# A change to a kernel

A Trainium2 kernel in raw Bass. Each change is traced through the code before it is run; then its result is given, and at the end why.

## The inputs

From the reference program:

~~~python
kernel_name = 'mk_prb_d2_jaxref_r4_e8b04a'
~~~

The reference program's inputs, by name, type and shape:

~~~text
L0_attn_x: float32 [16, 512, 256]
L0_attn_W_qkv: float32 [768, 256]
L0_ffn_w_gate: float32 [704, 256]
L0_ffn_w_up: float32 [704, 256]
L0_ffn_w_down: float32 [256, 704]
L1_attn_Wq: float32 [256, 256]
L1_attn_Wk: float32 [256, 256]
L1_attn_Wv: float32 [256, 256]
L1_ffn_Wq: float32 [256, 256]
L1_ffn_routers: float32 [255, 256]
L1_ffn_leaf_keys: float32 [256, 256]
L1_ffn_leaf_values: float32 [256, 256]
L1_ffn_Wout_w: float32 [256, 256]
L1_ffn_Wout_b: float32 [256]
~~~

## The kernel

This version passes the check below. Parts that the changes do not touch are left out, as marked.

~~~python
import numpy as np
import concourse.bass as bass
from concourse import mybir
from contextlib import ExitStack
F32, F32R, BF16, U32 = mybir.dt.float32, mybir.dt.float32r, mybir.dt.bfloat16, mybir.dt.uint32
ACT, ALU, AX = mybir.ActivationFunctionType, mybir.AluOpType, mybir.AxisListType
P = 128
NBATCH, SEQ, C = 16, 512, 256
T = SEQ // P
CB = C // P
FF = 704
FC = FF // 2
FB = 6
BLK = 16
H, D = 16, 16
HG = 4
NG = H // HG
LEAVES, DEPTH = 256, 8
# ... lines 19 to 22 left out
UNITS = H * T
Q_PART = (0, 0, 1, 1, 0, 2)
K_PART = (0, 1, 0, 1, 2, 0)
KDATA = len(Q_PART) * D
# ... lines 27 to 34 stand in the diff
    20: [("gu", 2)], 21: [("gu", 3)], 22: [("h_scale", 1)], 23: [("PT", 3)], 24: [("hT", 0), ("h_magic", 1), ("PV0", 3)],
    26: [("gu", 4), ("D", 0)], 27: [("gu", 5), ("ln1_stats", 0)], 28: [("h_scale", 2), ("ln1_apply", 0)],
    30: [("hT", 1), ("h_magic", 2)], 32: [("gu", 6), ("D", 1)], 33: [("gu", 7), ("ln1_stats", 1)],
# ... lines 38 to 52 stand in the diff
    "D": [("D", "V")], "xn1T": [("xn1T", "AV")], "QK": [("QK", "A")], "V1": [("V1", "A")], "gate": [("gate", "A")],
    "leafT": [("leafT", "A")], "out": [("out", "V")],
}
NBANK = 3
BANK, FILL_NO, ACT_NO = {}, {}, {}
FILLS, ACT_FIRSTS = [0] * NBANK, [0] * NBANK
for _pos in sorted(DENSE):
    for _step, _i in DENSE[_pos]:
        for _name, _readers in FILLINGS.get(_step, ()):
            _k = len(BANK) % NBANK
            BANK[_name, _i] = _k
            FILLS[_k] += 1
            FILL_NO[_name, _i] = FILLS[_k]
# ... lines 66 to 71 stand in the diff
        eng.wait_ge(sem, v)
def wait_apart(eng, passed, *waits):
    for sem, b, per_batch, k in waits:
        v = b * per_batch + k
        if not isinstance(v, int) or v > 0:
            eng.wait_ge(sem, v)
            eng.sem_inc(passed, 1)
def program(nc, x_in, w_qkv0, w_gate, w_up, w_down, wq1, wk1, wv1, wqf, routers, leaf_values, wout, wout_b,
            cos_in, sin_in, sign_in, out):
    ctx = ExitStack()
    with ctx:
        def sb(name, shape, dt=F32):
            return ctx.enter_context(nc.sbuf_tensor(name, shape, dt))
        def sem(name):
            return ctx.enter_context(nc.semaphore(name))
        ident = sb("ident", [P, P])
# ... lines 88 to 91 left out
        bias = sb("bias", [P, C])
        A0 = sb("A0", [P, 2, CB, C], F32R)
        Wv0 = sb("Wv0", [P, 2, CB, C], F32R)
        Wgu = sb("Wgu", [P, 2, CB, 2 * FF], F32R)
        Wd = sb("Wd", [P, FB, C])
        Wqk = sb("Wqk", [P, 2, CB, 4 * P], F32R)
        Wv1 = sb("Wv1", [P, 2, CB, C], F32R)
        GW = sb("GW", [P, 2, CB, LEAVES], F32R)
        LV = sb("LV", [P, 2, C])
        x = sb("x", [P, T, C])
        y = sb("y", [P, 2, T, C])
        xn = sb("xn", [P, T, C])
        xnT = sb("xnT", [P, 2, CB, SEQ], F32R)
        v0 = sb("v0", [P, 2, T, C], F32R)
        qT = sb("qT", [P, 2, CB, SEQ], F32R)
        pq = sb("pq", [P, 4, SEQ])
        PT = sb("PT", [P, 2, T, P], F32R)
# ... lines 109 to 115 stand in the diff
        KS = sb("KS", [P, H, SEQ], BF16)
        V1 = sb("V1", [P, 2, T, H, D + 1])
        pe_buf = sb("pe_buf", [P, 2, SEQ])
        oT = sb("oT", [P, SEQ])
        stats = sb("stats", [P, 2, T, 6])
        mv = sb("mv", [P, 2, T, 2])
        veps = sb("veps", [P, 2, T])
        rstd = sb("rstd", [P, 2, T])
# ... lines 124 to 129 left out
        rsum0 = sb("rsum0", [P, T])
        negm = sb("negm", [P, 2, T, HG])
        nmr = sb("nmr", [P, 2, T, HG])
        nm = sb("nm", [P, 2, T, 3, HG], BF16)
        nmT = sb("nmT", [3 * HG, SEQ], BF16)
        rs = sb("rs", [P, T, HG])
        fo = sb("fo", [P, T, HG, D])
        qxv = hv[:, :, :].rearrange("p a n -> p (a n)")[:, 0:T * C]
        qxc = hc[:, :, :].rearrange("p a n -> p (a n)")[:, 0:T * C]
# ... lines 139 to 145 stand in the diff
        EX = [ctx.enter_context(nc.psum_tensor(f"exp{i}", [P, SEQ], F32)) for i in range(2)]
        PV = ctx.enter_context(nc.psum_tensor("pv", [P, SEQ], F32))
        every_bank = [*bank, *MX, *EX, PV]
        filled = [sem(f"filled{i}") for i in range(NBANK)]
        act_read = [sem(f"act_read{i}") for i in range(NBANK)]
        read = [sem(f"read{i}") for i in range(NBANK)]
        x_loaded, y_stored = sem("x_loaded"), sem("y_stored")
        ln_stats = [sem("ln0_stats"), sem("ln1_stats")]
# ... lines 154 to 157 left out
        QSEM = ("amax", "scale", "recip", "rscale", "norm", "mask", "magic", "add", "sub", "done")
        qx = {n: sem("qx_" + n) for n in QSEM}
        qh = {n: sem("qh_" + n) for n in QSEM}
        qw = {n: sem("qw_" + n) for n in QSEM}
        s0_max, s0_exp, s0_rsum = sem("s0_max"), sem("s0_exp"), sem("s0_rsum")
        biased, y_ready = sem("biased"), sem("y_ready")
        rope_q, rope_k = sem("rope_q"), sem("rope_k")
        part0, rest1, part1, part2 = sem("part0"), sem("rest1"), sem("part1"), sem("part2")
        leaf = sem("leaf")
        stacked = sem("stacked")
        max_filled, max_read = sem("max_filled"), sem("max_read")
        nm_split, nm_turned, nm_copied, nm_stacked = sem("nm_split"), sem("nm_turned"), sem("nm_copied"), sem("nm_stacked")
        exp_filled, exp_done, pv_done = sem("exp_filled"), sem("exp_done"), sem("pv_done")
        o_copied, o_turned, o_recip, o_read, y_done = (sem("o_copied"), sem("o_turned"), sem("o_recip"), sem("o_read"),
                                                       sem("y_done"))
        passed = [sem("sync_passed"), sem("vector_passed"), sem("gpsimd_passed")]
        w_loaded = {n: sem("ld_" + n) for n in ("att", "qk", "gu", "down", "route", "leaf", "const")}
        router_zero, iden_zero, consts = sem("router_zero"), sem("iden_zero"), sem("consts")
        pads, wfilled, wfirst, wsecond, ones_set = sem("pads"), sem("wfilled"), sem("wfirst"), sem("wsecond"), sem("ones_set")
# ... lines 177 to 186 left out
        route_raw = qs_f[:, GU * C:GU * C + 4 * C].rearrange("p (w e c) -> p w e c", w=2, e=2)
        leaf_raw = pe_buf[:, :, :].rearrange("p a n -> p (a n)").rearrange("p (w e c) -> p w e c", w=2, e=2)
# ... lines 189 to 199 stand in the diff
        out_view = out.rearrange("b (t p) c -> b p t c", p=P)
        def product(out_, lhs, rhs, first, last):
# ... lines 202 to 205 left out
        for c in range(CB):
# ... lines 207 to 230 left out
        for j in range(0, FB, 2):
            PREP.append(("plain", 2 * C, Wd[:, j:j + 2, :].rearrange("p j c -> p (j c)"), None, 1.0))
        SECONDS = []
        for k in range(len(PREP)):
# ... lines 235 to 247 stand in the diff
                wait_for(eng, read[BANK["QK", w]], b, FILLS[BANK["QK", w]], FILL_NO["QK", w])
            wait_for(eng, stacked, b - 1, 16 * STACKS * NG, 16 * STACKS * NG)
            wait_for(eng, part2, b - 1, 2, 2)
            ops.tensor_tensor(ebuf[:, i, :], even, cos[:, :], ALU.mult).then_inc(turned_by, 1)
            ops.tensor_tensor(rtmp[:, i, :], odd, sin[:, :], ALU.mult).then_inc(turned_by, 1)
            wait_for(eng, turned_by, b, 6, 2)
            ops.tensor_tensor(ebuf[:, i, :], ebuf[:, i, :], rtmp[:, i, :], ALU.subtract).then_inc(turned_by, 1)
            ops.tensor_tensor(even, even, sin[:, :], ALU.mult).then_inc(turned_by, 1)
            ops.tensor_tensor(odd, odd, cos[:, :], ALU.mult).then_inc(turned_by, 1)
# ... lines 257 to 260 left out
        def _(sp):
            sp.sem_inc(y_stored, 16)
            q0 = w_qkv0.rearrange("(w e p) c -> p w e c", w=3, e=2)
# ... lines 264 to 287 left out
            def stack(b, g):
# ... lines 289 to 293 left out
                for tens, which, q in ((QS, Q_PART, 0), (KS, K_PART, 1)):
                    for blk, part in enumerate(which):
                        for e in range(2):
                            r = blk * D + e * (D // 2)
                            sp.dma_start(tens[r:r + D // 2, HG * g:HG * g + HG, :],
                                         parts[32 * g:32 * g + 32, part, q, e, :]).then_inc(stacked, 16)
            def stack_max(b, g):
# ... lines 301 to 315 stand in the diff
                            continue
                        for g in range(NG):
                            if off == OFF_STACK[g]:
# ... lines 319 to 325 stand in the diff
                            sp.dma_start(out_view[b], y[:, (par + back) % 2, :, :]).then_inc(y_stored, 16)
            walk(sp, period)
            sp.wait_ge(y_stored, 16 * (NBATCH + 1))
        @block.tensor
        def _(pe):
# ... lines 331 to 417 left out
            def done(b, name, i):
# ... lines 419 to 421 left out
            def dense(b, step, i):
                if step in ("xnT", "xn1T", "xqT"):
# ... lines 424 to 430 left out
                    src = qxv.rearrange("p (t c) -> p t c", t=T) if step == "xqT" else xn[:, :, :]
# ... lines 432 to 434 left out
                elif step in ("v0", "V1"):
                    o = into(b, step, i)
                    src = "xnT" if step == "v0" else "xn1T"
# ... lines 438 to 537 left out
            def max_unit(b, u):
                h, t = divmod(u, T)
                if u % 16 == 0:
                    wait_for(pe, stacked, b, 16 * STACKS * NG, 16 * STACKS * (u // 16 + 1))
                wait_for(pe, max_read, b, UNITS, u - 1)
                nc.tensor.matmul(MX[u % 2][:, :], QS[0:KDATA, h, t * P:(t + 1) * P], KS[0:KDATA, h, :],
                                 start=True, stop=True).then_inc(max_filled, 1)
            def exp_unit(b, u):
                h, m = divmod(u, T)
                if u % 16 == 0:
                    wait_for(pe, nm_stacked, b, 16 * NG, 16 * (u // 16 + 1))
                wait_for(pe, exp_done, b, UNITS, u - 1)
                nc.tensor.matmul(EX[u % 2][:, :], KS[0:KALL, h, m * P:(m + 1) * P], QS[0:KALL, h, :],
                                 start=True, stop=True).then_inc(exp_filled, 1)
            def pv_unit(b, u, par):
                h, m = divmod(u, T)
                q = 32 * (h % HG)
                wait_for(pe, exp_done, b, UNITS, u + 1)
                if u % 16 == 0:
                    wait_for(pe, o_copied, b, NG, u // 16)
                nc.tensor.matmul(PV[q:q + D + 1, :], V1[:, par, m, h, :], pe_buf[:, u % 2, :],
                                 start=(m == 0), stop=(m == T - 1)).then_inc(pv_done, 1)
# ... lines 560 to 621 stand in the diff
            def wide(tens, f):
                return tens[:, f].rearrange("p c n -> p (c n)")
            act.wait_ge(w_loaded["const"], 64)
            for k, (kind, n, hi, lo, factor) in enumerate(PREP):
                act.wait_ge(wfilled, k + 1)
                src = every_bank[k % len(every_bank)][:, 0:n]
                if isinstance(factor, float) and factor == 1.0:
                    nc.scalar.activation(hi, src, ACT.Copy).then_inc(wfirst, 1)
# ... lines 630 to 640 left out
            def dense(b, par, step, i):
# ... lines 642 to 660 left out
                elif step == "gu":
                    if i == 0:
                        wait_for(act, leaf, b - 1, 2 * DEPTH - 1, 2 * DEPTH - 1)
                    elif i >= 2:
                        k = BANK["g", i - 2]
                        wait_for(act, read[k], b, FILLS[k], FILL_NO["g", i - 2])
# ... lines 667 to 672 stand in the diff
                elif step == "QK":
                    o = take(b, step, i)
                    out_of(b, step, i, pq[:, i, :], o[:, :])
                elif step == "V1":
                    o = take(b, step, i)
                    for k in range(2):
                        ins = nc.scalar.activation(V1[:, par, 2 * i + k, :, 0:D],
                                                   o[:, k * C:(k + 1) * C].rearrange("p (h d) -> p h d", h=H), ACT.Copy)
                        if k == 1:
                            ins.then_inc(read[BANK[step, i]], 1)
                elif step == "gate":
                    o = take(b, step, i)
                    if i == 0:
                        wait_for(act, qh["magic"], b, T, T)
                        wait_for(act, qh["done"], b, T, T)
                    nc.scalar.activation(gth[:, 2 * i:2 * i + 2, :].rearrange("p t n -> p (t n)"), o[:, :], ACT.Tanh,
                                         scale=0.5).then_inc(read[BANK[step, i]], 1)
# ... lines 690 to 704 stand in the diff
                    nc.scalar.activation(parts[:, 1, i, 1, :], pq[:, 2 * i, :], ACT.Copy).then_inc(part1, 1)
            def exp_unit(b, u):
                wait_for(act, exp_filled, b, UNITS, u + 1)
                wait_for(act, pv_done, b, UNITS, u - 1)
                nc.scalar.activation(pe_buf[:, u % 2, :], EX[u % 2][:, :], ACT.Exp, scale=D ** -0.5).then_inc(exp_done, 1)
            def copy_out(b, g):
                wait_for(act, pv_done, b, UNITS, 16 * (g + 1))
                wait_for(act, o_turned, b, NG, g)
                nc.scalar.activation(oT[:, :], PV[:, :], ACT.Copy).then_inc(o_copied, 1)
# ... lines 714 to 721 stand in the diff
                            continue
                        b, off = p - back, pos + back * POSITIONS
                        u = off - OFF_EXP
                        for g in range(NG):
                            if u == 16 * (g + 1):
                                copy_out(b, g)
                        if 0 <= u < UNITS:
                            exp_unit(b, u)
# ... lines 730 to 738 stand in the diff
            nc.vector.memset(V1[:, :, :, :, D:D + 1], 1.0).then_inc(consts, 1)
            nc.vector.memset(PV[:, :], 0.0).then_inc(consts, 1)
            def quantize_front(src, dst_amax, dst_scl, dst_rcp, s, n_done, div, inv):
                nc.vector.tensor_reduce(dst_amax, src, AX.X, ALU.max, apply_absolute_value=True).then_inc(s["amax"], 1)
                n_done("amax")
                nc.vector.tensor_scalar(dst_scl, dst_amax, 1.0 / div, SMALL, ALU.mult, ALU.max).then_inc(s["scale"], 1)
# ... lines 745 to 764 left out
            for k, (kind, n, hi, lo, factor) in enumerate(PREP):
                if kind == "pair":
                    dve.wait_ge(wfirst, k + 1)
                    nc.vector.scalar_tensor_tensor(lo, every_bank[k % len(every_bank)][:, 0:n], factor, hi.bitcast(F32),
                                                   ALU.mult, ALU.subtract).then_inc(wsecond, 1)
            def take(b, name, i):
# ... lines 771 to 773 left out
                else:
                    wait_for(dve, filled[k], b, FILLS[k], FILL_NO[name, i])
                return bank[k]
            def lo_of(b, name, i, tens, n):
                o = take(b, name, i)
                nc.vector.tensor_tensor(tens(1), o[:, 0:n], tens(0).bitcast(F32), ALU.subtract).then_inc(read[BANK[name, i]], 1)
            def ln_stat(b, L, t):
                nc.vector.bn_stats(stats[:, L, t, :], x[:, t, :]).then_inc(ln_stats[L], 1)
            def ln_agg(b, L, t):
                wait_apart(dve, passed[1], (ln_stats[L], b, T, t + 1))
                nc.vector.bn_aggr(mv[:, L, t, :], stats[:, L, t, :]).then_inc(ln_aggr[L], 1)
            def ln_apply(b, L, t):
                wait_for(dve, ln_rstd[L], b, 1 if L == 0 else T, 1 if L == 0 else t + 1)
                nc.vector.tensor_scalar(xn[:, t, :], x[:, t, :], mv[:, L, t, 0:1], rstd[:, L, t:t + 1],
                                        ALU.subtract, ALU.mult).then_inc(ln_done[L], 1)
            def dense(b, par, step, i):
                if step == "ln0_stats":
                    wait_for(dve, x_loaded, b, 16, 16)
                    for t in range(T):
                        ln_stat(b, 0, t)
# ... lines 794 to 801 stand in the diff
                    wait_for(dve, ln_done[0], b, T, T)
                    quantize_front(xn[:, :, :].rearrange("p t (k b) -> p (t k) b", b=BLK), amax_x[:, :], scl_x[:, :], rcp_x[:, :],
                                   qx, lambda n: wait_for(dve, qx[n], b, 1, 1), 6.0, BELOW1)
                elif step == "qx_magic":
                    wait_for(dve, qx["norm"], b, 1, 1)
                    wait_for(dve, leaf, b - 1, 2 * DEPTH - 1, 2 * DEPTH - 1)
                    quantize_magic(qxv, qxc, qx, lambda n: wait_for(dve, qx[n], b, 1, 1))
                elif step in ("xnT", "xn1T"):
# ... lines 810 to 817 left out
                elif step == "PT":
                    lo_of(b, step, i, lambda f: PT[:, f, :, :].rearrange("p m n -> p (m n)"), SEQ)
                elif step == "PV0":
                    wait_for(dve, read[BANK["S0", i]], b, FILLS[BANK["S0", i]], FILL_NO["S0", i])
                    nc.vector.reciprocal(rsum0[:, i:i + 1], sum0[:, i:i + 1]).then_inc(s0_rsum, 1)
                    wait_for(dve, s0_rsum, b, T, i + 1)
                    o = take(b, step, i)
                    nc.vector.scalar_tensor_tensor(x[:, i, :], o[:, 0:C], rsum0[:, i:i + 1], x[:, i, :], ALU.mult,
                                                   ALU.add).then_inc(read[BANK[step, i]], 1)
                elif step == "gu":
                    t, ch = divmod(i, 2)
                    o = take(b, "g", i)
                    if i == 0:
                        wait_for(dve, qx["done"], b, 1, 1)
                        wait_for(dve, filled[BANK["xqT", 1]], b, FILLS[BANK["xqT", 1]], FILL_NO["xqT", 1])
                    if ch == 0:
                        if t >= 2:
                            wait_for(dve, filled[BANK["hTb", t - 2]], b, FILLS[BANK["hTb", t - 2]], FILL_NO["hTb", t - 2])
                        elif t == 0:
                            nc.vector.memset(hv[:, 0, FF:FB * P], 0.0)
                    dst = hv[:, t % 2, ch * FC:(ch + 1) * FC]
# ... lines 839 to 843 left out
                elif step == "h_scale":
                    s = i % 2
                    for ch in range(2):
                        u = 2 * i + ch
                        wait_for(dve, read[BANK["u", u]], b, FILLS[BANK["u", u]], FILL_NO["u", u])
                    if i >= 2:
                        wait_for(dve, qh["done"], b, T, i - 1)
# ... lines 851 to 853 left out
                    wait_for(dve, qh["norm"], b, T, i + 1)
                    quantize_magic(hv[:, i % 2, 0:FF], hc[:, i % 2, :], qh, lambda n: wait_for(dve, qh[n], b, T, i + 1))
                elif step == "D":
                    o = take(b, step, i)
                    wait_for(dve, read[BANK["PV0", i]], b, FILLS[BANK["PV0", i]], FILL_NO["PV0", i])
                    nc.vector.tensor_tensor(x[:, i, :], o[:, 0:C], x[:, i, :], ALU.add).then_inc(read[BANK[step, i]], 1)
                elif step == "ln1_stats":
                    wait_for(dve, read[BANK["D", i]], b, FILLS[BANK["D", i]], FILL_NO["D", i])
                    ln_stat(b, 1, i)
                    ln_agg(b, 1, i)
                elif step == "ln1_apply":
                    ln_apply(b, 1, i)
                elif step == "rope_k":
                    rope(dve, nc.vector, b, 1, rope_k)
                elif step == "leaf":
                    for k in range(2):
                        wait_for(dve, read[BANK["gate", k]], b, FILLS[BANK["gate", k]], FILL_NO["gate", k])
                    wait_for(dve, leaf, b - 1, 2 * DEPTH - 1, 2 * DEPTH - 1)
                    n = 0
                    cur = None
                    for level in range(DEPTH):
# ... lines 875 to 877 left out
                        for side, add in ((0, -1.0), (1, 1.0)):
# ... lines 879 to 884 left out
                            else:
                                if side == 0:
                                    wait_for(dve, leaf, b, 2 * DEPTH - 1, n)
                                nc.vector.scalar_tensor_tensor(nxt[:, :, :, side], g, add, cur, ALU.add, ALU.mult)\
                                    .then_inc(leaf, 1)
                                n += 1
                        cur = (lfb if level % 2 == 0 else lfa)[:, :, 0:2 * nodes]
                    assert n == 2 * DEPTH - 1
# ... lines 893 to 903 stand in the diff
                if u % 16 == 0:
                    wait_for(dve, nm_split, b, 4 * NG, 4 * (g - 1))
                wait_for(dve, max_filled, b, UNITS, u + 1)
                nc.vector.tensor_reduce(negm[:, g % 2, t, h % HG:h % HG + 1], MX[u % 2][:, :], AX.X, ALU.max, negate=True)\
# ... lines 908 to 920 stand in the diff
                            continue
                        b, off = p - back, pos + back * POSITIONS
                        mu = off - OFF_MAX
                        if 0 <= mu < UNITS:
                            max_unit(b, mu)
                    for back in range(2):
                        if not lo <= back <= hi:
                            continue
                        b, off = p - back, pos + back * POSITIONS
# ... lines 930 to 938 stand in the diff
            nc.gpsimd.memset(route_raw[:, 0, 1, :], 0.0).then_inc(router_zero, 1)
            nc.gpsimd.memset(ident[:, :], 0.0).then_inc(iden_zero, 1)
# ... lines 941 to 950 left out
                nc.gpsimd.tensor_tensor(v, v, c, ALU.add).then_inc(s["add"], 1)
# ... lines 952 to 954 left out
                nc.gpsimd.tensor_tensor(vb, vb, scale.unsqueeze(2).to_broadcast([P, n, BLK]), ALU.mult).then_inc(s["done"], 1)
# ... lines 956 to 968 left out
            nc.gpsimd.tensor_tensor(wd_v, wd_v, wd_c, ALU.add).then_inc(qw["add"], 1)
# ... lines 970 to 975 left out
            ins.then_inc(qw["done"], 1)
            pool.wait_ge(wfilled, len(PREP))
            nc.gpsimd.memset(KS[KDATA:P, :, :], 1.0).then_inc(ones_set, 1)
            pool.wait_ge(ones_set, 1)
            def norm_rstd(b, L, t0, n, per, k):
                wait_apart(pool, passed[2], (ln_aggr[L], b, T, t0 + n))
                nc.gpsimd.tensor_scalar(veps[:, L, t0:t0 + n], mv[:, L, t0:t0 + n, 1], EPS, None, ALU.add).then_inc(ln_veps[L], 1)
# ... lines 983 to 989 stand in the diff
                    norm_rstd(b, 1, i, 1, T, i + 1)
                elif step == "qx_scale":
                    wait_for(pool, qx["rscale"], b, 1, 1)
                    wait_for(pool, filled[BANK["leafT", 1]], b - 1, FILLS[BANK["leafT", 1]], FILL_NO["leafT", 1])
                    quantize_norm(xn[:, :, :].rearrange("p t (k b) -> p (t k) b", b=BLK), as_blocks(qxv), rcp_x[:, :], 64, qx)
                elif step == "qx_magic":
                    wait_for(pool, qx["magic"], b, 1, 1)
                    quantize_round(qxv, qxc, as_blocks(qxv), scl_x[:, :], 64, qx, lambda n: wait_for(pool, qx[n], b, 1, 1))
                elif step == "h_scale":
                    s = i % 2
                    wait_for(pool, qh["rscale"], b, T, i + 1)
                    quantize_norm(as_blocks(hv[:, s, 0:FF]), as_blocks(hv[:, s, 0:FF]), rcp[:, s, :], FF // BLK, qh)
                elif step == "h_magic":
                    s = i % 2
                    wait_for(pool, qh["magic"], b, T, i + 1)
                    quantize_round(hv[:, s, 0:FF], hc[:, s, :], as_blocks(hv[:, s, 0:FF]), scl[:, s, :], FF // BLK, qh,
# ... lines 1006 to 1021 stand in the diff
                    nc.gpsimd.tensor_tensor(parts[:, 2, i, 1, :], pq[:, q, :], parts[:, 1, i, 1, :], ALU.subtract)\
                        .then_inc(part2, 1)
            def split_max(b, g):
                s = g % 2
                wait_apart(pool, passed[2], (max_read, b, UNITS, 16 * (g + 1)), (nm_turned, b, NG, g - 1))
                nc.gpsimd.tensor_copy(nm[:, s, :, 0, :], negm[:, s, :, :]).then_inc(nm_split, 1)
                wait_for(pool, nm_split, b, 4 * NG, 4 * g + 1)
                nc.gpsimd.tensor_tensor(nmr[:, s, :, :], negm[:, s, :, :], nm[:, s, :, 0, :], ALU.subtract).then_inc(nm_split, 1)
                wait_apart(pool, passed[2], (nm_split, b, 4 * NG, 4 * g + 2))
                nc.gpsimd.tensor_copy(nm[:, s, :, 1, :], nmr[:, s, :, :]).then_inc(nm_split, 1)
                wait_for(pool, nm_split, b, 4 * NG, 4 * g + 3)
                nc.gpsimd.tensor_tensor(nm[:, s, :, 2, :], nmr[:, s, :, :], nm[:, s, :, 1, :], ALU.subtract).then_inc(nm_split, 1)
            def add_out(b, g, par):
                wait_for(pool, o_read, b, NG, g + 1)
                if g == 0:
                    for i in range(2):
# ... lines 1038 to 1057 stand in the diff
def _tables():
    pair = (np.arange(P) % (HG * D // 2)) // HG
    inv = np.power(np.float32(10000.0), (np.float32(-2.0) * np.arange(D // 2, dtype=np.float32) / np.float32(D))).astype(np.float32)
    angle = (np.arange(SEQ, dtype=np.float32)[None, :] * inv[pair][:, None]).astype(np.float32).astype(np.float64)
    leaf = np.arange(LEAVES)
    lefts = DEPTH - np.array([bin(v).count("1") for v in leaf])
# ... lines 1064 to 1081 left out
~~~

## The check

Each version is built for the chip and then run in the instruction-level simulator with its race detector on. The run must end, and the outputs must be finite and agree with the reference within bounds. A version can fail by a data race, a semaphore race, a deadlock, NaN or inf, wrong values, a read of memory that it has not written, or a refusal by the build. The simulator fills memory that was never written with NaN and refuses most reads of bytes that still belong to an earlier tile. The race detector takes semaphore waits and drains, with what follows from them, as order. Queue order serves between TensorE's matmuls and transposes, except in the row-tile case below; on another engine it does not order a compute instruction's write after an earlier compute instruction's read, whatever the distance. It also counts as data races, when nothing orders them, two engines on one PSUM bank and 32-partition quadrant, reads included; two matmuls from different row tiles of one tiling mode into one bank and quadrant; and two Pool instructions in which different Q7 cores both read or both write the same 16 partitions, the cores being counted from each operand's start partition. A wait on an engine's compute instruction covers its earlier compute instructions. Most reads of SBUF or PSUM bytes last written under another tensor's name are refused, padding included.

## Change 1, to the kernel above

~~~diff
--- before.py
+++ after.py
@@ -27,8 +27,9 @@
 KALL = KDATA + 3
 STACKS = len(Q_PART) * 2 * 2
 DENSE = {
-    1: [("ln0_stats", 0)], 2: [("ln0_apply", 0)], 3: [("xnT", 0), ("xnT", 1), ("qx_scale", 0)],
-    4: [("v0", 0), ("q0", 0)], 5: [("q0", 1), ("qx_magic", 0)], 6: [("v0", 1)],
+    -14: [("load", 0)], -7: [("ln0_stats", 0)], -3: [("ln0_apply", 0)], -2: [("qx_scale", 0)],
+    0: [("xnT", 0)], 1: [("xnT", 1), ("qx_magic", 0)],
+    2: [("v0", 0)], 3: [("q0", 0)], 4: [("q0", 1)], 6: [("v0", 1)],
     7: [("S0", 0)], 8: [("S0", 1)], 9: [("S0", 2)], 10: [("S0", 3)],
     11: [("PT", 0)], 12: [("xqT", 0), ("xqT", 1)], 13: [("PV0", 0), ("PT", 1)],
     14: [("gu", 0)], 15: [("gu", 1), ("PV0", 1)], 16: [("h_scale", 0)], 17: [("PT", 2)], 18: [("h_magic", 0)], 19: [("PV0", 2)],
@@ -38,15 +39,18 @@
     34: [("h_scale", 3), ("ln1_apply", 1)], 36: [("hT", 2), ("h_magic", 3)], 38: [("D", 2)], 39: [("ln1_stats", 2)],
     40: [("ln1_apply", 2)], 42: [("hT", 3)], 44: [("D", 3)], 45: [("ln1_stats", 3)], 46: [("ln1_apply", 3)],
     48: [("xn1T", 0), ("xn1T", 1), ("bias", 0)], 50: [("QK", 0)], 51: [("QK", 1)], 52: [("gate", 0), ("rope_q", 0)],
-    53: [("gate", 1)], 54: [("QK", 2), ("leaf", 0)], 55: [("QK", 3)], 56: [("V1", 0), ("rope_k", 0)], 57: [("V1", 1), ("parts", 0)],
-    58: [("leafT", 0)], 59: [("leafT", 1), ("parts", 1)], 61: [("out", 0)], 62: [("out", 1)],
+    53: [("gate", 1)], 54: [("QK", 2), ("leaf", 0)], 55: [("QK", 3)], 56: [("V1", 0), ("rope_k", 0)], 57: [("V1", 1)],
+    58: [("leafT", 0), ("part0", 0)], 59: [("leafT", 1)], 60: [("part0", 1)], 61: [("out", 0), ("part1", 0)],
+    62: [("out", 1), ("part1", 1)],
 }
 POSITIONS = 64
 OFF_MAX = 16
-OFF_EXP = 40
-OFF_STACK = (6, 10, 26, 42)
-OFF_NM = tuple(OFF_MAX + 16 * g + 18 for g in range(NG))
-OFF_FIN = tuple(OFF_EXP + 16 * g + 17 for g in range(NG))
+OFF_EXP = 42
+OFF_STACK = (6, 12, 28, 44)
+OFF_SPLIT = (33, 49, 65, 81)
+OFF_NM = (38, 54, 70, 86)
+OFF_FIN = (59, 75, 91, 107)
+OFF_STORE = 109
 FILLINGS = {
     "xnT": [("xnT", "AV")], "v0": [("v0", "AV")], "q0": [("q0", "AV")], "S0": [("S0", "VA")], "PT": [("PT", "AV")],
     "xqT": [("xqT", "AV")], "PV0": [("PV0", "V")], "gu": [("g", "AV"), ("u", "V")], "hT": [("hTa", "A"), ("hTb", "A")],
@@ -66,6 +70,8 @@
             if _readers == "AV":
                 ACT_FIRSTS[_k] += 1
                 ACT_NO[_name, _i] = ACT_FIRSTS[_k]
+def turn_bank(off):
+    return (off - OFF_MAX + 1) % 2
 def wait_for(eng, sem, b, per_batch, k):
     v = b * per_batch + k
     if not isinstance(v, int) or v > 0:
@@ -109,7 +115,7 @@
         th = sb("th", [P, 2, FC])
         hv = sb("hv", [P, 2, FB * P])
         hc = sb("hc", [P, 2, FF])
-        hT = sb("hT", [P, FB, P])
+        hT = sb("hT", [P, 2 * T, P])
         ebuf = sb("ebuf", [P, 2, SEQ])
         parts = sb("parts", [P, 3, 2, 2, SEQ], BF16)
         QS = sb("QS", [P, H, SEQ], BF16)
@@ -139,7 +145,7 @@
         gth = hc[:, :, :].rearrange("p a n -> p (a n)")[:, 0:T * LEAVES].rearrange("p (t n) -> p t n", t=T)
         lfa = hv[:, :, :].rearrange("p a n -> p (a n)")[:, 0:T * LEAVES].rearrange("p (t n) -> p t n", t=T)
         lfb = th[:, :, :].rearrange("p a n -> p (a n)")[:, 0:T * LEAVES // 2].rearrange("p (t n) -> p t n", t=T)
-        leafT = xn[:, :, :].rearrange("p t c -> p (t c)").rearrange("p (m n) -> p m n", m=2)
+        leafT = hT[:, :, :].rearrange("p (m j) n -> p m (j n)", m=2)
         rtmp = parts[:, 2, :, :, :].rearrange("p q e n -> p (q e n)").bitcast(F32).rearrange("p (q n) -> p q n", q=2)
         bank = [ctx.enter_context(nc.psum_tensor(f"dense{i}", [P, SEQ], F32)) for i in range(NBANK)]
         MX = [ctx.enter_context(nc.psum_tensor(f"max{i}", [P, SEQ], F32)) for i in range(2)]
@@ -189,11 +195,11 @@
         wd_raw = pq[:, :, :].rearrange("p a n -> p (a n)")[:, 0:2 * FF].rearrange("p (r n) -> p r n", r=2)
         wd_v = hv[:, :, 0:FF]
         wd_c = hc[:, :, :]
-        x_f = x[:, :, :].rearrange("p t c -> p (t c)")
+        scales = hT[:, :, :].rearrange("p j n -> p (j n)")
         NWB = (GU * C + 2 * FF) // BLK
         NGB = GU * C // BLK
         NFB = FF // BLK
-        wamax, wscl, wrcp = (x_f[:, k * NWB:(k + 1) * NWB] for k in range(3))
+        wamax, wscl, wrcp = (scales[:, k * NWB:(k + 1) * NWB] for k in range(3))
         turned = xn[:, :, :].rearrange("p t c -> p (t c)").rearrange("p (w e c) -> p w e c", w=2, e=2)
         wout_t = ebuf[:, :, :].rearrange("p a n -> p (a n)")[:, 0:2 * C].rearrange("p (e c) -> p e c", e=2)
         x_view = x_in.rearrange("b (t p) c -> b p t c", p=P)
@@ -235,13 +241,23 @@
             SECONDS.append(sum(1 for kind, *_ in PREP[:k + 1] if kind == "pair"))
         FIRST = -1
         def walk(eng, period):
-            period(FIRST, 1, 0, True, 1)
-            period(0, 0, 0, True, 0)
-            with eng.Fori(0, (NBATCH - 2) // 2) as j:
-                period(2 * j + 1, 0, 1, True, 1)
-                period(2 * j + 2, 0, 1, True, 0)
-            period(NBATCH - 1, 0, 1, False, 1)
-            period(NBATCH, 1, 1, False, 0)
+            period(FIRST - 1, 1, 0, False, True, 0)
+            period(FIRST, 1, 0, True, True, 1)
+            period(0, 0, 0, True, True, 0)
+            with eng.Fori(0, (NBATCH - 4) // 2) as j:
+                period(2 * j + 1, 0, 1, True, True, 1)
+                period(2 * j + 2, 0, 1, True, True, 0)
+            period(NBATCH - 3, 0, 1, True, True, 1)
+            period(NBATCH - 2, 0, 1, True, False, 0)
+            period(NBATCH - 1, 0, 1, False, False, 1)
+            period(NBATCH, 1, 1, False, False, 0)
+        def steps(p, par, pos, dense, lead):
+            if dense:
+                for step, i in DENSE.get(pos, ()):
+                    yield p + 1, (par + 1) % 2, step, i
+            if lead:
+                for step, i in DENSE.get(pos - POSITIONS, ()):
+                    yield p + 2, par, step, i
         def rope(eng, ops, b, i, turned_by):
             even, odd = pq[:, 2 * i, :], pq[:, 2 * i + 1, :]
             for w in (2 * i, 2 * i + 1):
@@ -301,15 +317,13 @@
                 wait_apart(sp, passed[0], (nm_copied, b, NG, g + 1),
                            (nm_stacked, b, 16 * NG, 16 * g))
                 sp.dma_start(QS[KDATA:KALL, HG * g:HG * g + HG, :], nmT[:, :]).then_inc(nm_stacked, 16)
-            def period(p, lo, hi, dense, par):
+            def period(p, lo, hi, dense, lead, par):
                 for pos in range(POSITIONS):
-                    if dense and pos == 0:
-                        if p is FIRST:
-                            sp.wait_ge(qw["done"], 2)
-                        k = BANK["out", 1]
-                        wait_apart(sp, passed[0], (read[k], p, FILLS[k], FILL_NO["out", 1]),
-                                   (x_loaded, p, 16, 16))
-                        sp.dma_start(x[:, :, :], x_view[p + 1]).then_inc(x_loaded, 16)
+                    for b, b_par, step, _ in steps(p, par, pos, dense, lead):
+                        if step == "load":
+                            wait_apart(sp, passed[0], (biased, b - 1, 1, 1),
+                                       (x_loaded, b, 16, 0))
+                            sp.dma_start(x[:, :, :], x_view[b]).then_inc(x_loaded, 16)
                     for back in range(2):
                         off = pos + back * POSITIONS
                         if not lo <= back <= hi:
@@ -319,7 +333,7 @@
                                 stack(p - back, g)
                             if off == OFF_NM[g] + 1:
                                 stack_max(p - back, g)
-                        if off == OFF_FIN[NG - 1] + 2:
+                        if off == OFF_STORE:
                             b = p - back
                             wait_apart(sp, passed[0], (y_done, b, NG, NG),
                                        (y_stored, b, 16, 16))
@@ -560,62 +574,51 @@
             def turn_max(b, g, units_b, units):
                 wait_for(pe, nm_split, b, 4 * NG, 4 * (g + 1))
                 wait_for(pe, max_read, units_b, UNITS, units)
-                dst = MX[1][:, :].bitcast(BF16)
+                dst = MX[turn_bank(OFF_NM[g])][:, :].bitcast(BF16)
                 for t in range(T):
                     last = nc.tensor.transpose(dst[0:3 * HG, t * P:(t + 1) * P],
                                                nm[:, g % 2, t, :, :].rearrange("p i h -> p (i h)"), ident_bf[:, :])
                 last.then_inc(nm_turned, 1)
             def turn_out(b, g, units_b, units):
                 wait_for(pe, o_copied, b, NG, g + 1)
-                if units_b is not None:
-                    wait_for(pe, max_read, units_b, UNITS, units)
+                wait_for(pe, max_read, units_b, UNITS, units)
                 for t in range(T):
-                    last = nc.tensor.transpose(MX[0][:, t * P:(t + 1) * P], oT[:, t * P:(t + 1) * P], ident[:, :])
+                    last = nc.tensor.transpose(MX[turn_bank(OFF_FIN[g])][:, t * P:(t + 1) * P], oT[:, t * P:(t + 1) * P], ident[:, :])
                 last.then_inc(o_turned, 1)
-            def period(p, lo, hi, has_dense, par):
+            def period(p, lo, hi, has_dense, lead, par):
                 for pos in range(POSITIONS):
-                    for back in range(2):
-                        if not lo <= back <= hi:
-                            continue
-                        b, off = p - back, pos + back * POSITIONS
-                        for g in range(NG):
-                            if off - 1 == OFF_NM[g]:
-                                wait_for(pe, nm_copied, b, NG, g + 1)
-                            if off - 1 == OFF_FIN[g]:
-                                wait_for(pe, o_read, b, NG, g + 1)
-                    for back in range(2):
-                        if not lo <= back <= hi:
-                            continue
-                        b, off = p - back, pos + back * POSITIONS
-                        mu = off - OFF_MAX
-                        if 0 <= mu < UNITS:
-                            max_unit(b, mu)
-                    for back in range(2):
-                        if not lo <= back <= hi:
-                            continue
-                        b, off = p - back, pos + back * POSITIONS
-                        u = off - OFF_EXP
-                        if 0 <= u - 1 < UNITS:
-                            pv_unit(b, u - 1, (par + back) % 2)
-                        if 0 <= u < UNITS:
-                            exp_unit(b, u)
-                    for back in range(2):
-                        if not lo <= back <= hi:
-                            continue
-                        b, off = p - back, pos + back * POSITIONS
-                        issued = pos - OFF_MAX + 1
-                        if issued >= 0 and lo == 0:
-                            ub, un = p, issued
-                        else:
-                            ub, un = p - 1, min(issued + POSITIONS, UNITS)
+                    here = [(p - back, pos + back * POSITIONS, (par + back) % 2) for back in range(lo, hi + 1)]
+                    def maxima():
+                        for b, off, _ in here:
+                            for g in range(NG):
+                                if off - 1 == OFF_NM[g]:
+                                    wait_for(pe, nm_copied, b, NG, g + 1)
+                                if off - 1 == OFF_FIN[g]:
+                                    wait_for(pe, o_read, b, NG, g + 1)
+                        for b, off, _ in here:
+                            if 0 <= off - OFF_MAX < UNITS:
+                                max_unit(b, off - OFF_MAX)
+                    late = any(off - 1 in OFF_NM + OFF_FIN for b, off, _ in here)
+                    if not late:
+                        maxima()
+                    for b, off, _ in here:
+                        if 0 <= off - OFF_EXP < UNITS:
+                            exp_unit(b, off - OFF_EXP)
+                    for b, off, v_par in here:
+                        if 0 <= off - OFF_EXP - 1 < UNITS:
+                            pv_unit(b, off - OFF_EXP - 1, v_par)
+                    if late:
+                        maxima()
+                    issued = pos - OFF_MAX
+                    ub, un = (p, issued) if issued > 0 and lo == 0 else (p - 1, min(issued + POSITIONS, UNITS))
+                    for b, off, _ in here:
                         for g in range(NG):
                             if off == OFF_NM[g]:
                                 turn_max(b, g, ub, un)
                             if off == OFF_FIN[g]:
                                 turn_out(b, g, ub, un)
-                    if has_dense:
-                        for step, i in DENSE.get(pos, ()):
-                            dense(p + 1, step, i)
+                    for b, _, step, i in steps(p, par, pos, has_dense, lead):
+                        dense(b, step, i)
             walk(pe, period)
         @block.scalar
         def _(act):
@@ -667,6 +670,9 @@
                     o = take(b, "g", i)
                     nc.scalar.activation(th[:, i % 2, :], o[:, 0:FC], ACT.Tanh, scale=0.5).then_inc(act_read[BANK["g", i]], 1)
                 elif step == "hT":
+                    if i == 0:
+                        k = BANK["out", 1]
+                        wait_for(act, filled[k], b - 1, FILLS[k], FILL_NO["out", 1])
                     for name, j0, n in (("hTa", 0, 4), ("hTb", 4, 2)):
                         o = take(b, name, i)
                         out_of(b, name, i, hT[:, j0:j0 + n, :].rearrange("p j n -> p (j n)"), o[:, 0:n * P])
@@ -690,15 +696,13 @@
                 elif step == "leafT":
                     o = take(b, step, i)
                     out_of(b, step, i, leafT[:, i, :], o[:, :])
-                elif step == "parts":
-                    if i == 0:
-                        wait_for(act, rope_q, b, 6, 6)
-                    else:
-                        wait_for(act, rope_k, b, 6, 6)
+                elif step == "part0":
+                    wait_for(act, (rope_q, rope_k)[i], b, 6, 6)
                     if i == 0:
                         wait_for(act, stacked, b - 1, 16 * STACKS * NG, 16 * STACKS * NG)
                     nc.scalar.activation(parts[:, 0, i, 0, :], ebuf[:, i, :], ACT.Copy).then_inc(part0, 1)
                     nc.scalar.activation(parts[:, 0, i, 1, :], pq[:, 2 * i, :], ACT.Copy).then_inc(part0, 1)
+                elif step == "part1":
                     wait_for(act, rest1, b, 4, 2 * i + 1)
                     nc.scalar.activation(parts[:, 1, i, 0, :], ebuf[:, i, :], ACT.Copy).then_inc(part1, 1)
                     wait_for(act, rest1, b, 4, 2 * i + 2)
@@ -714,8 +718,8 @@
             def copy_max(b, g):
                 wait_for(act, nm_turned, b, NG, g + 1)
                 wait_for(act, nm_stacked, b, 16 * NG, 16 * g)
-                nc.scalar.activation(nmT[:, :], MX[1][:, :].bitcast(BF16)[0:3 * HG, 0:SEQ], ACT.Copy).then_inc(nm_copied, 1)
-            def period(p, lo, hi, has_dense, par):
+                nc.scalar.activation(nmT[:, :], MX[turn_bank(OFF_NM[g])][:, :].bitcast(BF16)[0:3 * HG, 0:SEQ], ACT.Copy).then_inc(nm_copied, 1)
+            def period(p, lo, hi, has_dense, lead, par):
                 for pos in range(POSITIONS):
                     for back in range(2):
                         if not lo <= back <= hi:
@@ -730,9 +734,8 @@
                         for g in range(NG):
                             if off == OFF_NM[g]:
                                 copy_max(b, g)
-                    if has_dense:
-                        for step, i in DENSE.get(pos, ()):
-                            dense(p + 1, (par + 1) % 2, step, i)
+                    for b, b_par, step, i in steps(p, par, pos, has_dense, lead):
+                        dense(b, b_par, step, i)
             walk(act, period)
         @block.vector
         def _(dve):
@@ -794,8 +797,8 @@
                     for t in range(T):
                         ln_agg(b, 0, t)
                 elif step == "ln0_apply":
-                    for k in ("out",):
-                        wait_for(dve, filled[BANK[k, 1]], b - 1, FILLS[BANK[k, 1]], FILL_NO[k, 1])
+                    k = BANK["xn1T", 1]
+                    wait_for(dve, filled[k], b - 1, FILLS[k], FILL_NO["xn1T", 1])
                     for t in range(T):
                         ln_apply(b, 0, t)
                 elif step == "qx_scale":
@@ -893,11 +896,9 @@
                 elif step == "out":
                     if i == 0:
                         wait_for(dve, biased, b, 1, 1)
-                        wait_for(dve, y_stored, b - 1, 16, 16)
                     o = take(b, step, i)
-                    nc.vector.tensor_tensor(y[:, par, 2 * i:2 * i + 2, :].rearrange("p t c -> p (t c)"), o[:, :],
-                                            x[:, 2 * i:2 * i + 2, :].rearrange("p t c -> p (t c)"), ALU.add)\
-                        .then_inc(read[BANK[step, i]], 1)
+                    half = y[:, par, 2 * i:2 * i + 2, :].rearrange("p t c -> p (t c)")
+                    nc.vector.tensor_tensor(half, o[:, :], half, ALU.add).then_inc(read[BANK[step, i]], 1)
             def max_unit(b, u):
                 h, t = divmod(u, T)
                 g = h // HG
@@ -908,13 +909,13 @@
                     .then_inc(max_read, 1)
             def normalise(b, g, par):
                 wait_for(dve, o_turned, b, NG, g + 1)
-                src = MX[0][:, :].rearrange("p (t h r) -> p t h r", t=T, h=HG)
+                src = MX[turn_bank(OFF_FIN[g])][:, :].rearrange("p (t h r) -> p t h r", t=T, h=HG)
                 wait_for(dve, y_done, b, NG, g)
                 nc.vector.reciprocal(rs[:, :, :], src[:, :, :, D]).then_inc(o_recip, 1)
                 wait_for(dve, o_recip, b, NG, g + 1)
                 nc.vector.tensor_tensor(fo[:, :, :, :], src[:, :, :, 0:D], rs[:, :, :].unsqueeze(3).to_broadcast([P, T, HG, D]),
                                         ALU.mult).then_inc(o_read, 1)
-            def period(p, lo, hi, has_dense, par):
+            def period(p, lo, hi, has_dense, lead, par):
                 for pos in range(POSITIONS):
                     for back in range(2):
                         if not lo <= back <= hi:
@@ -930,9 +931,8 @@
                         for g in range(NG):
                             if off == OFF_FIN[g]:
                                 normalise(b, g, (par + back) % 2)
-                    if has_dense:
-                        for step, i in DENSE.get(pos, ()):
-                            dense(p + 1, (par + 1) % 2, step, i)
+                    for b, b_par, step, i in steps(p, par, pos, has_dense, lead):
+                        dense(b, b_par, step, i)
             walk(dve, period)
         @block.gpsimd
         def _(pool):
@@ -983,7 +983,7 @@
                 wait_for(pool, ln_veps[L], b, per, k)
                 nc.gpsimd.tensor_tensor(rstd[:, L, t0:t0 + n], veps[:, L, t0:t0 + n], nhalf[:, :].to_broadcast([P, n]),
                                         ALU.pow).then_inc(ln_rstd[L], 1)
-            def dense(b, step, i):
+            def dense(b, par, step, i):
                 if step == "ln0_stats":
                     norm_rstd(b, 0, 0, T, 1, 1)
                 elif step == "ln1_stats":
@@ -1006,16 +1006,19 @@
                                    lambda n: wait_for(pool, qh[n], b, T, i + 1))
                 elif step == "bias":
                     wait_for(pool, ln_done[1], b, T, T)
-                    nc.gpsimd.tensor_tensor(x[:, :, :], x[:, :, :], bias[:, :].unsqueeze(1).to_broadcast([P, T, C]),
+                    wait_for(pool, y_stored, b - 2, 16, 32)
+                    nc.gpsimd.tensor_tensor(y[:, par, :, :], x[:, :, :], bias[:, :].unsqueeze(1).to_broadcast([P, T, C]),
                                             ALU.add).then_inc(biased, 1)
                 elif step == "rope_q":
                     rope(pool, nc.gpsimd, b, 0, rope_q)
-                elif step == "parts":
+                elif step == "part0":
                     q = 2 * i
                     wait_for(pool, part0, b, 4, 2 * i + 1)
                     nc.gpsimd.tensor_tensor(ebuf[:, i, :], ebuf[:, i, :], parts[:, 0, i, 0, :], ALU.subtract).then_inc(rest1, 1)
                     wait_for(pool, part0, b, 4, 2 * i + 2)
                     nc.gpsimd.tensor_tensor(pq[:, q, :], pq[:, q, :], parts[:, 0, i, 1, :], ALU.subtract).then_inc(rest1, 1)
+                elif step == "part1":
+                    q = 2 * i
                     wait_for(pool, part1, b, 4, 2 * i + 1)
                     nc.gpsimd.tensor_tensor(parts[:, 2, i, 0, :], ebuf[:, i, :], parts[:, 1, i, 0, :], ALU.subtract)
                     wait_for(pool, part1, b, 4, 2 * i + 2)
@@ -1038,20 +1041,19 @@
                         wait_for(pool, read[BANK["out", i]], b, FILLS[BANK["out", i]], FILL_NO["out", i])
                 dst = y[:, par, :, g * HG * D:(g + 1) * HG * D]
                 nc.gpsimd.tensor_tensor(dst, dst, fo[:, :, :, :].rearrange("p t h d -> p t (h d)"), ALU.add).then_inc(y_done, 1)
-            def period(p, lo, hi, has_dense, par):
+            def period(p, lo, hi, has_dense, lead, par):
                 for pos in range(POSITIONS):
                     for back in range(2):
                         if not lo <= back <= hi:
                             continue
                         b, off = p - back, pos + back * POSITIONS
                         for g in range(NG):
-                            if off == OFF_NM[g] - 2:
+                            if off == OFF_SPLIT[g]:
                                 split_max(b, g)
                             if off == OFF_FIN[g]:
                                 add_out(b, g, (par + back) % 2)
-                    if has_dense:
-                        for step, i in DENSE.get(pos, ()):
-                            dense(p + 1, step, i)
+                    for b, b_par, step, i in steps(p, par, pos, has_dense, lead):
+                        dense(b, b_par, step, i)
             walk(pool, period)
 _INS = ["L0_attn_x", "L0_attn_W_qkv", "L0_ffn_w_gate", "L0_ffn_w_up", "L0_ffn_w_down", "L1_attn_Wq", "L1_attn_Wk",
         "L1_attn_Wv", "L1_ffn_Wq", "L1_ffn_routers", "L1_ffn_leaf_values", "L1_ffn_Wout_w", "L1_ffn_Wout_b"]
~~~

### Trace

1. Hunks in order.
 - `DENSE`: adds `load` at -14. Moves `ln0_stats`, `ln0_apply` and `qx_scale` to -7, -3, -2. `xnT` goes to 0 and 1, and `parts` splits into `part0`/`part1`.
 - Offsets: `OFF_EXP` 42; new stack, split, NM, FIN and store tables; `turn_bank`.
 - `hT` grows to `[P, 8, P]`; `leafT` moves from `xn` to `hT`; `wamax/wscl/wrcp` move from `x` to `hT`.
 - `walk` gains a period and a `lead` flag; `steps` is new.
 - SP: `load` waits on `biased`; the `qw["done"]` and `read[out]` waits go.
 - PE: exp precedes pv, maxima are sometimes late, turn waits use one unit fewer.
 - ACT: `hT` waits on `filled[out]`; part steps split.
 - DVE: `ln0_apply` waits on `xn1T`; `out` adds into `y`.
 - Pool: bias writes `y` after `y_stored`; `OFF_SPLIT`.

2. Does `walk` cover 16 batches with the right parity? Period -2 leads batch 0. Period -1 runs dense 0 and leads 1. The `Fori` has (16-4)//2 = 6 trips, periods 1..12. Then 13 leads 15, 14 runs dense 15, 15 has no dense, and 16 drains. Batch p+1 gets `(par + 1) % 2` and p+2 gets `par`: always b % 2. Period -2 has lo=1, hi=0, so `here` is empty. Each batch appears once.

3. Bank numbering: `sorted(DENSE)` begins with negative keys, none of which has `FILLINGS`. The fill order stays xnT 0, xnT 1, v0 0, q0 0, q0 1, v0 1, which is the order in which PE meets them at 0, 1, 2, 3, 4, 6. The late order also stays: V1, leafT, out.

4. `x`: load b waits `(biased, b - 1, 1, 1)` = b. Bias b-1 on Pool is the last reader and waits `ln_done[1]`, which covers DVE's reads and writes of `x`. `(x_loaded, b, 16, 0)` = 16b asks that load b-1 has landed. For b=0 both waits vanish. The old first wait protected the scale arrays, which no longer live in `x`. Whether a left-out preparation line stages anything else in `x` is not visible.

5. Scales in `hT`: GU appears in left-out lines; if it is 2·704/128 = 11, `NWB` = (2816+1408)/16 = 264 and three take 792 of 1024 columns. ACT's first `hT` write follows PE transposes of `hv` that Pool finished in `h_magic`, after its weight work.

6. `leafT` in `hT`: 2 × 512 columns fit 8 × 128 exactly, under the same tensor name. Could ACT write leafT while D still reads `hT`? `take(b, "leafT", i)` waits a fill that PE issues after D 3 (position 44); MATMULs complete in program order according to the Trainium skill's TensorE page. The reverse direction, hT(b) over out(b-1), is held by `wait_for(act, filled[k], b - 1, ..., FILL_NO["out", 1])`. Both directions have a wait.

7. `xn`: `ln0_apply` b now runs at position 61 of period b-2. The last readers are the xn1T transposes of b-1, position 48, and the new wait names `filled` of xn1T 1. No leafT remains there. Pool's earlier read in `qx_scale` b-1 is behind DVE's `qx["done"]` wait in gu 0.

8. `hv`: Pool's `qx_scale` b writes `qxv` at position 62, over `lfa` of b-1. It waits `filled[leafT 1]` of b-1, position 59. PE's final reads are therefore done, and DVE's leaf levels precede those. `qxc` over `gth` happens in `qx_magic` behind `leaf` of b-1.

9. `y`: `wait_for(pool, y_stored, b - 2, 16, 32)` = 16b. With the initial 16, store b-2 finishes at exactly 16b. That store is issued at 109-64 = 45 of period b-1, bias at 48, and `y_done` g=3 comes at 43. Does the order close a loop with SP's load at 50? The load waits bias b, bias waits the store that SP issued at 45: no loop. DVE `out` waits `biased`, so its removed `y_stored` wait follows transitively; `add_out` g=0 waits `read` of both outs.

10. Turns: max unit u uses `MX[u % 2]`. At position 38, unit 22 goes to bank 0, and `turn_bank(38)` = 23 % 2 = 1. The wait is `max_read` ≥ 22, covering unit 21, bank 1's last user. At 59, unit 43 is in bank 1 and the turn in bank 0, after 43 reads, covering unit 42. At 11 (off 75), ub = p-1, un = 59 covers unit 58, bank 0. At 22 (off 86): units 0..5 are read, bank 1. At 27 and 43: bank 0. Period 16 uses (15, min(pos+48, 64)). The next unit in the turned bank waits `nm_copied` or `o_read`, because `maxima` holds those waits even when late. No two engines meet in one bank.

11. PE exp before pv: is there a cycle? exp u waits exp_done u-1; ACT's exp u-2 came earlier. pv u-1 waits exp_done u, ACT's exp u-1, which needs pv_done u-2. At u=16, PE issues exp 16, then pv 15. ACT runs exp 15, then `copy_out` waiting pv_done 16, then exp 16. pv 16 waits `o_copied` 1. It advances. At a late position such as 55, ACT's `copy_max` follows its exp of 54, and PE's pv needs only that exp.

12. Offsets against waits. Split 33 needs 16 maxima, issued by 31. Split 49 needs 32, by 47. Split 65 needs 48, by 63. Split 81 needs 64, by 79. Each NM follows by five, and `stack_max` at 39, 55, 71, 87 precedes exps at 42, 58, 74, 90. DVE's `nm_split` wait at u=16 is 16b, last batch's split at position 17, before 32. Stacks 6, 12, 28, 44 precede maxima 16, 32, 48, 64. Restacking of group g comes at off 70, 76, 92, 108, after exps ending at 57, 73, 89, 105. The guards inside `stack` are left out.

13. Parts: `part0` gives 1,2 then 3,4; `rest1` the same; `part1` waits `rest1` 2i+1 and 2i+2. ACT's order part0 0, part0 1, part1 0, part1 1 matches Pool's. `rtmp` half i is overwritten only after rope i, through `part0` and `rest1`. The last part2 is at position 62, stack 0 at 6 of the next period.

14. Other engines' `dense` receives `load` and part names. The printed branches select by name; their unprinted parts cannot be checked. Space grows by 1 KiB; the whole sum is not printed.

15. Forecast: no certain fault and no unordered pair is found in the printed lines. The riskiest new access is ACT's write of `hT` over leafT bytes, closed by the `filled[out]` wait; next is the earlier load into `x`, closed by `biased`. A pass is expected, with remaining doubt in the left-out preparation and stack waits.

Verdict before the run: it passes the check (chance of passing: 80 in 100).

### Result

The version passed the check.

## Why change 1 passed

A near version deadlocked:

~~~text
DeadlockException: Deadlock detected!
simulate(): machine quiescent with 10 timeline(s) still parked — deadlock:
  Core 0: SP waits for an instruction of its own.
  The program has branches, so an instruction said to be still to come may never run.
  Core 0: SP is stuck at I-209 (EventSemaphore, just before kernel.py:323): y_stored (Sem110) is 16 and must be >= 32. SP I-409 (DMACopy, kernel.py:337) would add 16, but comes 143 instructions after this wait, on the same engine; 5 more instructions would add to it.
[cut]
~~~

From that version to this one (the hunks that bear on the fault; 15 others are left out):

~~~diff
--- before.py
+++ after.py
@@ -28,5 +28,5 @@
 STACKS = len(Q_PART) * 2 * 2
 DENSE = {
-    -16: [("load", 0)], -7: [("ln0_stats", 0)], -3: [("ln0_apply", 0)], -2: [("qx_scale", 0)],
+    -14: [("load", 0)], -7: [("ln0_stats", 0)], -3: [("ln0_apply", 0)], -2: [("qx_scale", 0)],
     0: [("xnT", 0)], 1: [("xnT", 1), ("qx_magic", 0)],
     2: [("v0", 0)], 3: [("q0", 0)], 4: [("q0", 1)], 6: [("v0", 1)],
@@ -48,6 +48,8 @@
 OFF_EXP = 42
 OFF_STACK = (6, 12, 28, 44)
-OFF_NM = tuple(OFF_MAX + 16 * g + 22 for g in range(NG))
-OFF_FIN = tuple(OFF_EXP + 16 * g + 17 for g in range(NG))
+OFF_SPLIT = (33, 49, 65, 81)
+OFF_NM = (38, 54, 70, 86)
+OFF_FIN = (59, 75, 91, 107)
+OFF_STORE = 109
 FILLINGS = {
     "xnT": [("xnT", "AV")], "v0": [("v0", "AV")], "q0": [("q0", "AV")], "S0": [("S0", "VA")], "PT": [("PT", "AV")],
@@ -101,4 +105,5 @@
         GW = sb("GW", [P, 2, CB, LEAVES], F32R)
         LV = sb("LV", [P, 2, C])
+        x = sb("x", [P, T, C])
         y = sb("y", [P, 2, T, C])
         xn = sb("xn", [P, T, C])
@@ -317,9 +322,7 @@
                     for b, b_par, step, _ in steps(p, par, pos, dense, lead):
                         if step == "load":
-                            if isinstance(b, int) and b < 2:
-                                sp.wait_ge(wfilled, (CB, 3 * CB)[b])
-                            wait_apart(sp, passed[0], (y_stored, b - 2, 16, 32),
+                            wait_apart(sp, passed[0], (biased, b - 1, 1, 1),
                                        (x_loaded, b, 16, 0))
-                            sp.dma_start(y[:, b_par, :, :], x_view[b]).then_inc(x_loaded, 16)
+                            sp.dma_start(x[:, :, :], x_view[b]).then_inc(x_loaded, 16)
                     for back in range(2):
                         off = pos + back * POSITIONS
@@ -331,5 +334,5 @@
                             if off == OFF_NM[g] + 1:
                                 stack_max(p - back, g)
-                        if off == OFF_FIN[NG - 1] + 2:
+                        if off == OFF_STORE:
                             b = p - back
                             wait_apart(sp, passed[0], (y_done, b, NG, NG),
@@ -1042,5 +1049,5 @@
                         b, off = p - back, pos + back * POSITIONS
                         for g in range(NG):
-                            if off == OFF_NM[g] - 5:
+                            if off == OFF_SPLIT[g]:
                                 split_max(b, g)
                             if off == OFF_FIN[g]:
~~~

The delicate place is the double buffer `y` with the early load. In the passing version SP's load of batch b waits `(biased, b - 1, 1, 1)`, which Pool raises at position 48, two before the load at 50. Reuse of `y` is guarded on Pool instead, by `wait_for(pool, y_stored, b - 2, 16, 32)`. Bias 2 sits at position 48 of period 1. Store 0, at `OFF_STORE = 109`, is position 45 of that period and sits on another queue, so SP can reach it.

The near version loaded straight into `y` and put `(y_stored, b - 2, 16, 32)` on SP before the load. For b = 2 that asks for 32, at position 48 of period 0. The initial `sp.sem_inc(y_stored, 16)` gives 16. The next 16 comes from store 0, at offset 107 + 2 = 109, position 45 of period 1, later on the same SP queue. The message says this: `y_stored` is 16, needs 32, and I-409 on the same engine comes 143 instructions later. Moving the load from -16 to -14 alone would not cure it, since position 50 of period 0 is still too early (not run).

The rule comes from the code and the message: an engine cannot pass a wait whose increment it issues itself further on.

On a chip. No chip run of this version is shown, and a pass in the simulator leaves that open.

The trace in hindsight. The forecast was right. Step 9 decided it: it placed store b-2 at position 45 and bias b at 48 of period b-1, then asked whether the load at 50 closes a loop. Step 4 supplied the load's own wait, 16b on `x_loaded` and b on `biased`.

Recounted: six `Fori` trips; turn banks 1 at 38, 54, 70, 86 and 0 at 59, 75, 91, 107; 16b for `y_stored`.

Step 5 guessed `GU` as 11, since its line is left out. Steps 4, 12 and 14 left preparation, `stack` and unprinted branches open. The run settles those doubts for the checker.

To carry over. When a prefetch is moved a period or more ahead, compare the position of each semaphore wait before it with the position of the instruction that raises that semaphore, first on the same queue, for the first batch whose threshold exceeds the initial increment.
